# A change to a kernel

A Trainium2 kernel in raw Bass. Each change is traced through the code before it is run; then its result is given, and at the end why.

## The inputs

The reference program's inputs, by name, type and shape:

~~~text
x: float32 [6250, 128]
src: int32 [200000]
dst: int32 [200000]
edge_type_2: int32 [200000]
edge_type_64: int32 [200000]
edge_weight: float32 [200000]
L0_gnn_W_self: float32 [128, 128]
L0_gnn_b_self: float32 [128]
L0_gnn_W_msg: float32 [128, 128]
L0_gnn_b_msg: float32 [128]
L0_gnn_rel_emb: float32 [64, 128]
L1_gnn_W0: float32 [128, 128]
L1_gnn_b0: float32 [128]
L1_gnn_W1: float32 [128, 128]
L1_gnn_b1: float32 [128]
L1_gnn_attention: float32 [2, 4, 32]
L1_gnn_scale: float32 [2, 4, 32]
L1_gnn_offset: float32 [2, 4, 32]
L2_gnn_W_data: float32 [128, 128]
L2_gnn_b_data: float32 [128]
L2_gnn_W_control: float32 [128, 128]
L2_gnn_b_control: float32 [128]
L2_gnn_W_self: float32 [128, 128]
L2_gnn_b_self: float32 [128]
L3_gnn_W: float32 [128, 128]
L3_gnn_b: float32 [128]
~~~

## The kernel

This version passes the check below. Parts that the changes do not touch are left out, as marked.

~~~python
import concourse.bass as bass
from concourse import mybir
from contextlib import ExitStack
P = 128
ALU = mybir.AluOpType
ACT = mybir.ActivationFunctionType
AX = mybir.AxisListType
F32 = mybir.dt.float32
BF16 = mybir.dt.bfloat16
I32 = mybir.dt.int32
U32 = mybir.dt.uint32
U8 = mybir.dt.uint8
RMAX = bass.bass_isa.ReduceOp.max
QUAD = 4
GROUP = 16
PAIR = 4
HEADS = 4
XW = 132
REC = 16
F_W = 0
H_DL, H_SL = 2, 4
B_REL, B_TYPE, B_TS, B_TD = 12, 13, 14, 15
NTE = 50
def gnn_four_layers_kernel(nc, t, out):
# ... lines 25 to 34 left out
    BUCKETS = NT * NT
# ... lines 36 to 38 left out
    rec_d = nc.dram_tensor("records", (P * NREC, REC // 4), F32, kind="Internal").ap()
    with ExitStack() as ctx:
        def sb(name, shape, dt, c=ctx):
            return c.enter_context(nc.sbuf_tensor(name, shape, dt))
        def sem(name, c=ctx):
            return c.enter_context(nc.semaphore(name))
# ... lines 45 to 47 left out
        def twice(ap, n):
            return ap.unsqueeze(2).broadcast_to([P, n, 2])
# ... lines 50 to 69 left out
        with ExitStack() as c1:
# ... lines 71 to 75 left out
            after = sb("after", [P, P], F32, c1)
# ... lines 77 to 84 left out
            null = sb("null", [P, 8 * GROUP, REC // 4], F32, c1)
            run = sb("run", [NT, 2, 2, NT], F32, c1)
# ... lines 87 to 90 left out
            loads = sem("loads", c1)
            pads = sem("pads", c1)
            consts = sem("consts", c1)
            pool_step = sem("pool_step", c1)
            prep = sem("prep", c1)
            null_ok = sem("null_ok", c1)
            nulled = sem("nulled", c1)
            c0 = ExitStack()
# ... lines 99 to 104 left out
            with nc.Block() as block:
# ... lines 106 to 113 left out
                @block.scalar
                def _(act):
                    act.wait_ge(pads, 5)
                    for tl, name in ((ety2, "edge_type_2"), (ety64, "edge_type_64"), (ew, "edge_weight")):
                        load_edges(act, tl, name)
                @block.sync
                def _(sp):
                    sp.wait_ge(pads, 5)
                    for tl, name in ((esrc, "src"), (edst, "dst")):
                        load_edges(sp, tl, name)
                    sp.wait_ge(null_ok, 2)
                    r = rec_d.rearrange("(p c) w -> p (c w)", p=P)
                    W = REC // 4
                    step = 8 * GROUP
                    n = 0
                    for a in range(0, NREC, step):
                        b = min(a + step, NREC)
                        sp.dma_start(r[:, a * W:b * W], null[:, 0:b - a, :].rearrange("p c w -> p (c w)")).then_inc(nulled, 16)
                        n += 16
                @block.gpsimd
                def _(gp):
                    gp.iota(esrc[:, :].rearrange("p (a b) -> p a b", b=PADS), pattern=[[0, COLS // PADS], [1, PADS]],
                            base=PAD, channel_multiplier=0).then_inc(pads, 1)
                    gp.iota(edst[:, :].rearrange("p (a b) -> p a b", a=PADS), pattern=[[1, PADS], [0, COLS // PADS]],
                            base=PAD, channel_multiplier=0).then_inc(pads, 1)
                    gp.iota(iota_f[:, :], pattern=[[1, P]], base=0, channel_multiplier=0,
                            allow_small_or_imprecise_dtypes=True).then_inc(consts, 1)
                    gp.iota(iota_b[:, :], pattern=[[1, 2 * P]], base=0, channel_multiplier=0,
                            allow_small_or_imprecise_dtypes=True).then_inc(consts, 1)
                    gp.iota(bucket[:, :], pattern=[[1, NT]], base=0, channel_multiplier=NT,
                            allow_small_or_imprecise_dtypes=True).then_inc(consts, 1)
                    for m, v in ((ident_f, 0.0), (ident_b, 0.0), (earlier.rearrange("p k n -> p (k n)"), 1.0), (after, 1.0)):
                        gp.memset(m[:, :], v).then_inc(pool_step, 1)
                    gp.memset(ones_f[:, :], 1.0).then_inc(consts, 1)
                    gp.memset(zero_b[:, :], 0.0).then_inc(consts, 1)
                    gp.memset(one_b[:, :], 1.0).then_inc(consts, 1)
                    gp.memset(eps[:, 0:1], 1e-5).then_inc(consts, 1)
                    gp.memset(eps[:, 1:2], 1e-9).then_inc(consts, 1)
                    gp.wait_ge(pool_step, 4)
                    for m in (ident_f, ident_b):
                        gp.affine_select(out=m[:, :], in_=m[:, :], compare_op=ALU.not_equal, fill=1.0,
                                         base=0, pattern=[[-1, P]], channel_multiplier=1).then_inc(consts, 1)
                    gp.affine_select(out=before, in_=before, compare_op=ALU.is_gt, fill=0.0,
                                     base=0, pattern=[[-1, P]], channel_multiplier=1).then_inc(consts, 1)
                    gp.affine_select(out=after[:, :], in_=after[:, :], compare_op=ALU.is_gt, fill=0.0,
                                     base=0, pattern=[[1, P]], channel_multiplier=-1).then_inc(consts, 1)
                @block.vector
                def _(v):
# ... lines 162 to 178 left out
                    link(v.tensor_copy(rec_h[:, 0:COLS, H_SL:H_SL + 2], twice(tmp[:, :], COLS)))
# ... lines 180 to 184 left out
                    link(v.tensor_copy(ts_p[:, 0:COLS, :], twice(esrc[:, :], COLS)))
# ... lines 186 to 190 left out
                    link(v.tensor_copy(rec_h[:, 0:COLS, H_DL:H_DL + 2], twice(tmp[:, :], COLS)))
                    link(v.tensor_copy(td_b[:, 0:COLS], edst[:, :]))
                    link(v.tensor_copy(td_p[:, 0:COLS, :], twice(edst[:, :], COLS)))
# ... lines 194 to 199 left out
                    link(v.tensor_scalar(rec_8[:, 0:COLS, B_REL], ety64[:, :], 0.0, float(REL - 1), ALU.max, ALU.min))
                    v.wait_ge(consts, 12)
            c0.close()
            with ExitStack() as c2:
# ... lines 204 to 215 left out
                with nc.Block() as block:
                    @block.vector
                    def _(v):
                        def onehots(g_first, par):
                            cols = bass.ds(g_first, GROUP)
                            equal(v, hts[:, par, :, :], ts_p[:, cols, :], GROUP, NTE)
                            ins = equal(v, htd[:, par, :, :], td_p[:, cols, :], GROUP, NTE)
                            ins.then_inc(hot, 1)
                        with v.Fori(0, HN) as i:
                            for par in range(2):
                                v.wait_ge(counted, 2 * i + par + 1)
                                onehots(i * 2 * GROUP + par * GROUP, par)
                        v.wait_ge(counted, 2 * HN + 3)
                        n = [0]
                        def link(ins):
                            n[0] += 1
                            ins.then_inc(ostep, 1)
                            v.wait_ge(ostep, n[0])
                        link(v.tensor_scalar(cnti[:, :], pH[:, 0:NT], float(P - 1), None, ALU.add))
                        link(v.tensor_scalar(cnti[:, :], cnti[:, :], 7, None, ALU.logical_shift_right))
                        link(v.tensor_scalar(cnt[:, :], cnti[:, :], -1.0, 0.0, ALU.add, ALU.max))
                        link(v.tensor_tensor_scan(incl[:, :], ones_f[0:NT, 0:NT], cnt[:, :], 0.0, ALU.mult, ALU.add))
                        link(v.tensor_tensor(cnt[:, :], incl[:, :], cnt[:, :], ALU.subtract))
                        link(v.tensor_tensor(cnt[:, :], cnt[:, :], bucket[:, :], ALU.subtract))
                        v.wait_ge(tri_done, 2)
                        link(v.tensor_scalar(cnt[:, :], cnt[:, :], pB[0:NT, 0:1], float(BUCKETS - 1), ALU.add, ALU.add))
                        link(v.tensor_scalar(run[:, :, 1, :], cnt[:, :].unsqueeze(1).broadcast_to([NT, 2, NT]),
                                             float(P), None, ALU.mult))
                        link(v.tensor_copy(n_over[:, :], pB[0:1, 8:9]))
                    @block.tensor
                    def _(pe):
                        pe.matmul(pH[:, 0:NT], zero_b[:, 0:NT], zero_b[:, 0:NT], start=True, stop=False, skip_group_check=True).then_inc(counted, 2)
                        with pe.Fori(0, HN) as i:
                            for par in range(2):
                                pe.wait_ge(hot, 2 * i + par + 1)
                                for k in range(GROUP):
                                    mm = pe.matmul(pH[:, 0:NT], hts[:, par, k, 0:NT], htd[:, par, k, 0:NT], start=False, stop=False, skip_group_check=True)
                                mm.then_inc(counted, 1)
                        pe.matmul(pH[:, 0:NT], zero_b[:, 0:NT], zero_b[:, 0:NT], start=False, stop=True, skip_group_check=True).then_inc(counted, 1)
                        pe.wait_ge(ostep, 5)
                        pe.matmul(pB[0:NT, 0:1], after[0:NT, 0:NT], incl[:, NT - 1:NT], start=True, stop=True).then_inc(tri_done, 1)
                        pe.matmul(pB[0:1, 8:9], incl[:, NT - 1:NT], ones_f[0:NT, 0:1], start=True, stop=True).then_inc(tri_done, 1)
            with ExitStack() as c2:
# ... lines 259 to 309 left out
                with nc.Block() as block:
                    @block.vector
                    def _(v):
                        v.sem_inc(s_rank, DEPTH)
                        v.sem_inc(s_base, DEPTH)
                        def hot(g, par):
                            cols = bass.ds(g * GROUP, GROUP)
# ... lines 317 to 320 left out
                        def places(g, par, hf):
                            h = 2 * g + hf
                            mine = slice(hf * HALF, (hf + 1) * HALF)
                            cols = bass.ds(g * GROUP + hf * HALF, HALF)
# ... lines 325 to 343 left out
                        with v.Fori(0, NG2) as i:
                            for par in range(2):
                                g = 2 * i + par
                                for w in range(GROUP // QUAD):
                                    q = g * (GROUP // QUAD) + w
                                    v.wait_ge(s_turned, q + 1)
                                    for k in range(QUAD):
                                        col = w * QUAD + k
                                        ins = v.scalar_tensor_tensor(out=junk[:, w % 2, k, 0:(k + 1) * P], in0=pK[w % 2][:, 0:(k + 1) * P], scalar=key[:, bass.ds(g * GROUP + col, 1)],
# ... lines 353 to 394 left out
                    @block.tensor
                    def _(pe):
                        pe.sem_inc(s_look, DEPTH)
                        pe.matmul(pR[0:NT, 0:2 * P], zero_b[:, 0:NT], iota_b[:, :], start=True, stop=False, skip_group_check=True)
                        def keys_and_turn(q, w, par, g):
                            pe.wait_ge(s_rank, q + 1)
                            for k in range(QUAD):
                                col = g * GROUP + w * QUAD + k
                                for part, st in ((ts64_b, True), (td_b, False)):
                                    pe.matmul(pK[w % 2][:, k * P:(k + 1) * P], part[:, bass.ds(col, 1)].broadcast_to([P, P]), ident_b[:, :], start=st, stop=not st)
# ... lines 405 to 460 left out
                    @block.scalar
                    def _(act):
                        act.sem_inc(s_ht, DEPTH)
                        with act.Fori(0, NG2) as i:
                            for par in range(2):
                                g = 2 * i + par
                                for w in range(GROUP // QUAD):
                                    q = g * (GROUP // QUAD) + w
                                    act.wait_ge(s_turned, q + 1)
                                    act.wait_ge(s_look, q + 1)
                                    act.activation(run[:, w % 2, 0, :], pR[0:NT, 0:NT], ACT.Copy).then_inc(s_run, 1)
                                    act.activation(hT[:, w % 2, :, :].rearrange("p k n -> p (k n)"), pT[w % 2][0:NT, 0:QUAD * P], ACT.Copy).then_inc(s_ht, 1)
                        act.wait_ge(s_deg, 4)
                        act.activation(degs[:, :], degs[:, :], ACT.Sqrt).then_inc(s_deg, 1)
                        act.wait_ge(s_wt, 3)
                        act.activation(WT[:, :, :].rearrange("p w n -> p (w n)"), pK[0][:, 0:2 * P], ACT.Copy).then_inc(s_wc, 1)
                        act.activation(relT[:, :], pK[0][:, 2 * P:2 * P + REL], ACT.Copy).then_inc(s_wc, 1)
                        for j, (a, b) in enumerate(PARTS):
                            act.wait_ge(s_tp, j + 1)
                            if j >= 2:
                                act.wait_ge(s_y, j - 1)
                            act.activation(xT[:, j % 2, 0:b - a, :].rearrange("p n d -> p (n d)"), pK[j % 2][:, 0:(b - a) * P], ACT.Copy).then_inc(s_xt, 1)
                    @block.sync
                    def _(sp):
                        for j, w in enumerate(("L0_gnn_W_msg", "L0_gnn_W_self")):
                            sp.dma_start(wnat[:, j, :], t[w]).then_inc(s_load, 16)
                        sp.dma_start(wnat[0:REL, 2, :], t["L0_gnn_rel_emb"]).then_inc(s_load, 16)
                        for j, w in enumerate(("L0_gnn_b_msg", "L0_gnn_b_self")):
                            sp.dma_start(bias[:, j, :], t[w].rearrange("(a n) -> a n", a=1).broadcast_to([P, P])).then_inc(s_load, 16)
                        last = P - 1
                        assert 0 < N - last * NT < NT
                        sp.wait_ge(s_pad, 1)
                        for a, b in by_sixteens(last):
                            sp.dma_start(B[a:b, :, :], t["x"][a * NT:b * NT, :].rearrange("(p t) d -> p t d", t=NT)).then_inc(s_load, 16)
                        sp.dma_start(B[last:P, 0:N - last * NT, :], t["x"][last * NT:N, :].rearrange("(p t) d -> p t d", p=P - last)).then_inc(s_load, 16)
                    @block.gpsimd
                    def _(gp):
                        gp.memset(B[96:P, N - (P - 1) * NT:NT, :], 0.0).then_inc(s_pad, 1)
                        gp.wait_ge(nulled, 16 * -(-NREC // (8 * GROUP)))
                        for g in range(4 * NG2):
                            gp.wait_ge(s_idx, g + 1)
                            for k in range(g * HALF, (g + 1) * HALF):
                                gp.indirect_dma_start(rec_d, bass.IndirectOffsetOnAxis(ap=idx[:, k:k + 1], axis=0), rec[:, k, :], None).then_inc(s_sent[g % 2], 16)
                        gp.wait_ge(s_sent[0], 2 * NG2 * 16 * HALF)
                        gp.wait_ge(s_sent[1], 2 * NG2 * 16 * HALF)
        RC = BUCKETS + 2 * GROUP
        recs = sb("recs", [P, RC, REC // 4], F32)
        recs_h = recs[:, :, :].bitcast(BF16)
        recs_8 = recs[:, :, :].bitcast(U8)
        A = sb("A", [P, NT, XW], F32)
        X2 = sb("X2", [P, NT, 3, P], BF16)
        sl_f = sb("sl_f", [P, RC], F32)
        NI = NOV // (2 * PAIR)
        NJ = max(d for d in range(1, 9) if NI % d == 0)
        NOB = NJ * 2 * PAIR
        over = sb("over", [P, NOB, REC // 4], F32)
        over_h = over[:, :, :].bitcast(BF16)
        over_8 = over[:, :, :].bitcast(U8)
        over_rel = sb("over_rel", [P, NOB, 2], BF16)
        over_sl = over_rel[:, :, :].rearrange("p c b -> p (c b)").bitcast(F32)
        tiles = sb("tiles", [1, NOB, 2], U8)
        A1 = X[:, :, :, :].rearrange("p t s d -> p t (s d)").bitcast(F32)
        early = X2[:, :, :, :].rearrange("p t s d -> p (t s d)")
# ... lines 524 to 542 stand in the diff
        HALVES = [(0, QUAD), (QUAD, G7)]
        DV = P // HEADS
        WEIGHTS = {1: ["L1_gnn_W1", "L1_gnn_W0"], 2: ["L2_gnn_W_data", "L2_gnn_W_control"], 3: ["L2_gnn_W_self", "L3_gnn_W"], 4: []}
        BIASES = {1: ["L1_gnn_b1", "L1_gnn_b0"], 2: ["L2_gnn_b_data", "L2_gnn_b_control"], 3: ["L2_gnn_b_self", "L3_gnn_b"], 4: []}
        VECTORS = {1: ["att", "scale1", "off1", "off0"], 2: ["scale0"], 3: [], 4: []}
        USES = {1: 6, 2: 6, 3: 8, 4: 0}
        STATS = {1: 2, 2: 2, 3: 1, 4: 1}
        STEPS = {1: 18, 2: 17, 3: 5, 4: 5}
        def vector_of(name):
            if name == "att":
                return t["L1_gnn_attention"][1, :, :].rearrange("h d -> (h d)")
# ... lines 554 to 560 left out
        def tiles_of(eng, g, destination):
            return nc.values_load_multi_w_load_instructions(
                tiles[0:1, bass.ds(g * PAIR, PAIR), (1 if destination else 0):(2 if destination else 1)].rearrange("a c b -> a (c b)"),
                engines=(eng.engine,), min_val=0, max_val=NT - 1, skip_runtime_bounds_check_because="records hold tiles below NT")[1]
        def aggregate_shared(mode, name, acc):
            by_source = mode in ("relation", "typed")
            wide = 2 * P if by_source else P
            cdt = F32 if mode == "weighted" else BF16
            width = {"weighted": XW, "relation": P + 1}.get(mode, P)
            CONV = 1 if mode == "plain" else 2
            with ExitStack() as c:
                h1 = sb(f"h1{name}", [P, 2, PAIR, 2 * P if mode == "typed" else P], cdt, c)
                h2 = sb(f"h2{name}", [P, 2, PAIR, P], cdt, c)
                h3 = sb(f"h3{name}", [P, 2, PAIR, P], BF16, c) if mode == "relation" else None
                Cs = sb(f"Cs{name}", [P, 2, PAIR, wide], cdt, c)
                pC = [ps(f"pC{name}{i}", [P, PAIR, wide], c) for i in range(2)]
                pO = [ps(f"pO{name}{i}", [P, PAIR, 2 * P], c) for i in range(2)]
                s_block = sem(f"s_block{name}", c)
                s_codes = sem(f"s_codes{name}", c)
                s_h1 = sem(f"s_h1{name}", c)
                s_c = sem(f"s_c{name}", c)
                s_cs = sem(f"s_cs{name}", c)
# ... lines 583 to 589 stand in the diff
                        sl = recs_h[:, :, H_SL:H_SL + 2]
                        if mode == "relation":
                            v.memset(h3[:, :, :, :], 0.0).then_inc(s_ready, 1)
                        if mode == "weighted":
                            v.tensor_copy(sl_f[:, :], recs_h[:, :, H_SL]).then_inc(s_ready, 1)
                        if mode == "typed":
                            v.memset(acc[:, :, :], 0.0)
                            v.scalar_tensor_tensor(out=sl, in0=twice(recs_8[:, :, B_TYPE], RC), scalar=float(P), in1=sl,
                                                   op0=ALU.mult, op1=ALU.add).then_inc(s_ready, 1)
                        if mode == "plain":
                            v.scalar_tensor_tensor(out=sl, in0=twice(recs_8[:, :, B_TYPE], RC), scalar=-float(P), in1=sl,
# ... lines 601 to 607 stand in the diff
                            if mode == "weighted":
                                v.tensor_copy(over_sl[:, :], over_h[:, :, H_SL]).then_inc(s_codes, 1)
                            if mode == "typed":
                                v.scalar_tensor_tensor(out=osl, in0=twice(over_8[:, :, B_TYPE], NOB), scalar=float(P), in1=osl,
                                                       op0=ALU.mult, op1=ALU.add).then_inc(s_codes, 1)
                            v.tensor_copy(tiles[:, :, :], over_8[0:1, :, B_TS:B_TD + 1]).then_inc(s_codes, 1)
                            v.wait_ge(s_codes, o * CONV + CONV)
                            apart(v)
                        def hot(g, at, par):
                            v.wait_ge(s_c, g + 1)
                            these = bass.ds(at, PAIR)
                            if mode == "weighted":
                                v.tensor_tensor(h2[:, par, :, :], iota_f[:, :].unsqueeze(1).broadcast_to([P, PAIR, P]),
                                                over_h[:, these, H_DL].unsqueeze(2).broadcast_to([P, PAIR, P]), ALU.is_equal)
                                for k in range(PAIR):
                                    ins = v.tensor_scalar(h1[:, par, k, :], iota_f[:, 0:P], over_sl[:, bass.ds(at + k, 1)],
                                                          over[:, bass.ds(at + k, 1), F_W], ALU.is_equal, ALU.mult)
                            else:
                                equal(v, h2[:, par, :, :], over_h[:, these, H_DL:H_DL + 2], PAIR, P)
                                if mode == "relation":
# ... lines 628 to 633 stand in the diff
                                hot(2 * (o * NJ + j) + par, j * (2 * PAIR) + par * PAIR, par)
                        def add(o, j):
                            for par in range(2):
                                g = 2 * (o * NJ + j) + par
                                bs = tiles_of(v, 2 * j + par, by_source)
                                v.wait_ge(s_o, g + 3)
                                for k in range(PAIR):
                                    v.wait_ge(s_acc, (g + 2) * PAIR + k)
                                    dst = acc[:, bass.ds(bs[k], 1), 0:width].rearrange("p a w -> p (a w)")
                                    v.tensor_tensor(dst, dst, pO[par][:, k, 0:width], ALU.add).then_inc(s_acc, 1)
# ... lines 644 to 649 stand in the diff
                                        hots(o, j + 1)
                                    add(o, j)
                            with v.If((o * NJ + NJ - 1) * (2 * PAIR) < count):
                                add(o, NJ - 1)
                        with v.If(0 < count):
                            block_of_chunks(0)
                            with v.If(NOB < count):
# ... lines 657 to 662 stand in the diff
                        def evacuate(g, par):
# ... lines 664 to 673 stand in the diff
                                    for par in range(2):
                                        evacuate(2 * i + par, par)
                        with act.If(0 < count):
                            block_of_chunks(0)
                            with act.If(NOB < count):
# ... lines 679 to 684 stand in the diff
                        pe.sem_inc(s_o, DEPTH)
                        def table(g, par):
                            pe.wait_ge(s_h1, g + 1)
                            pe.wait_ge(s_cs, g + 1)
                            for k in range(PAIR):
                                if by_source:
                                    mm = pe.matmul(pC[par][:, k, 0:P], h1[:, par, k, 0:P], h2[:, par, k, :], start=True, stop=True)
                                    if mode == "relation":
                                        mm = pe.matmul(pC[par][:, k, P:2 * P], h3[:, par, k, :], h2[:, par, k, :], start=True, stop=True)
                                    else:
                                        mm = pe.matmul(pC[par][:, k, P:2 * P], h1[:, par, k, P:2 * P], h2[:, par, k, :], start=True, stop=True)
# ... lines 696 to 699 left out
                        def block_of_chunks(o):
                            pe.wait_ge(s_codes, o * CONV + CONV)
                            apart(pe)
                            with pe.Fori(0, NJ) as j:
                                i = o * NJ + j
                                with pe.If(i * (2 * PAIR) < count):
                                    table(2 * i, 0)
                                    table(2 * i + 1, 1)
                                    for par in range(2):
# ... lines 709 to 711 left out
                                        pe.wait_ge(s_acc, g * PAIR + PAIR)
                                        for k in range(PAIR):
                                            o_k = pO[par][:, k, 0:XW if mode == "weighted" else P]
                                            if mode == "relation":
                                                pe.matmul(pO[par][:, k, P:P + 1], Cs[:, par, k, P:2 * P], one_b[:, :], start=True, stop=True)
                                            if mode == "weighted":
                                                mm = pe.matmul(o_k, Cs[:, par, k, :], A[:, bass.ds(As[k], 1), :].rearrange("p a w -> p (a w)"), start=True, stop=True)
                                            else:
                                                for s in range(3):
                                                    mm = pe.matmul(o_k, Cs[:, par, k, 0:P], X[:, bass.ds(As[k], 1), s, :].rearrange("p a w -> p (a w)"),
                                                                   start=(s == 0), stop=(s == 2 and not by_source))
                                                if mode == "relation":
                                                    for s in range(3):
                                                        mm = pe.matmul(o_k, Cs[:, par, k, P:2 * P], relx[:, s, :], start=False, stop=(s == 2))
                                                if mode == "typed":
                                                    for s in range(3):
                                                        mm = pe.matmul(o_k, Cs[:, par, k, P:2 * P], X2[:, bass.ds(As[k], 1), s, :].rearrange("p a w -> p (a w)"),
                                                                       start=False, stop=(s == 2))
                                        mm.then_inc(s_o, 1)
                        with pe.If(0 < count):
                            block_of_chunks(0)
                            with pe.If(NOB < count):
                                with pe.Fori(1, NI // NJ) as o:
                                    with pe.If(o * NOB < count):
                                        block_of_chunks(o)
        def aggregate_own(mode, name, acc, k):
            by_source = mode in ("relation", "typed")
# ... lines 739 to 743 left out
            NHB = 4 if mode == "relation" else 2
            nW, nV = len(WEIGHTS[k]), len(VECTORS[k])
            with ExitStack() as c:
                h1 = sb(f"g1{name}", [P, NHB, most, H * P], cdt, c)
                if mode == "relation":
# ... lines 749 to 755 left out
                rel_t = sb(f"rel_t{name}", [REL, P], F32, c) if mode == "relation" else None
# ... lines 757 to 759 left out
                if mode == "relation":
# ... lines 761 to 777 left out
                if mode == "relation":
# ... lines 779 to 791 left out
                s_rel, s_relm = [sem(f"{n}{name}", c) if mode == "relation" else None for n in ("t_rel", "t_relm")]
                s_blank = sem(f"t_blank{name}", c) if mode == "relation" else None
# ... lines 794 to 813 left out
                with nc.Block() as block:
                    @block.sync
                    def _(sp):
                        for j, w in enumerate(WEIGHTS[k]):
                            sp.dma_start(wnat[:, j, :], t[w]).then_inc(s_load, 16)
                        for j, b in enumerate(BIASES[k]):
                            sp.dma_start(bsrc[:, j, :], t[b].rearrange("(a n) -> a n", a=1).broadcast_to([3, P])).then_inc(s_load, 16)
                        for j, b in enumerate(VECTORS[k]):
                            sp.dma_start(vec[:, j, :], vector_of(b).rearrange("(a n) -> a n", a=1).broadcast_to([P, P])).then_inc(s_load, 16)
                        if k == 4:
                            last = P - 1
                            held = N - last * NT
                            sent = 0
                            for m in range(NB):
                                lo, hi = m * G7, (m + 1) * G7
                                sp.wait_ge(s_new, m + 1)
                                for a, b in by_sixteens(last):
                                    sp.dma_start(out[a * NT:b * NT, :].rearrange("(p t) d -> p t d", t=NT)[:, lo:hi, :], B[a:b, lo:hi, :]).then_inc(s_out, 16)
                                    sent += 16
                                if lo < held:
                                    hi = min(hi, held)
                                    sp.dma_start(out[last * NT + lo:last * NT + hi, :].rearrange("(p t) d -> p t d", p=1), B[last:P, lo:hi, :]).then_inc(s_out, 16)
                                    sent += 16
                            sp.wait_ge(s_out, sent)
                    @block.vector
                    def _(v):
                        v.sem_inc(s_taken, 1)
                        if mode == "relation":
                            v.memset(h3, 0.0).then_inc(s_blank, 1)
                            v.wait_ge(s_blank, 1)
                        def make(i, q):
                            Q = i * NQ + q
                            if mode == "relation":
# ... lines 847 to 853 left out
                            own = bass.DynSlice(cut[q] * NT + b, n, NT) if by_source else bass.ds(b * NT + cut[q], n)
                            if mode == "weighted":
                                v.tensor_tensor(h2[:, par, 0:n, :], iota_f[:, :].unsqueeze(1).broadcast_to([P, n, P]),
                                                recs_h[:, own, H_DL].unsqueeze(2).broadcast_to([P, n, P]), ALU.is_equal)
                                for j in range(n):
                                    ch = b * NT + cut[q] + j
                                    ins = v.tensor_scalar(h1[:, par, j, :], iota_f[:, 0:P], sl_f[:, bass.ds(ch, 1)],
                                                          recs[:, bass.ds(ch, 1), F_W], ALU.is_equal, ALU.mult)
                            else:
                                equal(v, h2[:, par, 0:n, :], recs_h[:, own, H_DL:H_DL + 2], n, P)
                                if mode == "relation":
                                    equal(v, h3[:, par, 0:n, 0:64], rel_p[:, own, :], n, 64)
# ... lines 866 to 872 left out
                        def take(i):
                            dst = acc[:, bass.ds(i, 1), 0:(XW if mode == "weighted" else P)].rearrange("p a w -> p (a w)")
# ... lines 875 to 877 left out
                            else:
                                if mode == "relation":
                                    v.wait_ge(s_relm, i + 1)
                                    v.wait_ge(s_total, 2 * i + 1)
                                    degree = acc[:, bass.ds(i, 1), P]
# ... lines 883 to 912 left out
                        def node(m, tl, q):
# ... lines 914 to 957 left out
                            At, Bt = acc[:, T, 0:P], B[:, T, :]
                            at = (tl, q)
                            if k == 1:
                                if at == (0, 1):
                                    final_rows()
                                    step(v.tensor_scalar(sd[:, :], acc[:, T, P], 1.0, None, ALU.max))
# ... lines 964 to 980 left out
                                if at == (4, 2):
                                    v.wait_ge(s_read, pn(m, 6))
                                    step(v.tensor_tensor(sqr[:, :, :], A[:, T, 0:P], vector(0), ALU.mult))
# ... lines 984 to 986 left out
                                if at == (4, 4):
                                    after()
                                    step(v.scalar_tensor_tensor(out=A[:, T, P:XW], in0=m4[:, :, :], scalar=0.2, in1=m4[:, :, :], op0=ALU.mult, op1=ALU.max))
# ... lines 990 to 1007 left out
                            if k == 2:
                                if at == (0, 1):
                                    final_rows()
                                    step(v.tensor_scalar(v4[:, :, :], acc[:, T, P:XW], 1e-30, None, ALU.max))
# ... lines 1012 to 1052 left out
                            if k == 3:
                                for u, (when, hf) in enumerate((((0, 7), 0), ((1, 5), 1))):
                                    lo, hi = HALVES[hf]
                                    if at == when:
# ... lines 1057 to 1059 left out
                                        dst = acc[:, m * G7 + lo:m * G7 + hi, 0:P]
# ... lines 1061 to 1092 left out
                        def batch(o, m):
                            for tl in range(G7):
# ... lines 1095 to 1103 left out
                                if mode == "relation":
# ... lines 1105 to 1115 left out
                    @block.scalar
                    def _(act):
                        act.sem_inc(s_cs, PRE)
                        def weights():
                            if nW:
                                act.wait_ge(s_written, 1)
                                act.activation(WT[:, :, :], pN[:, 0:nW, :], ACT.Copy).then_inc(s_read, 1)
                        def node(m, tl, q):
# ... lines 1124 to 1137 left out
                            def turned(use, hf):
                                lo, hi = HALVES[hf]
                                act.wait_ge(s_written, pn(m, use + 1))
                                act.activation(xT[:, 0:hi - lo, :], pN[:, 0:hi - lo, :], ACT.Copy).then_inc(s_read, 1)
# ... lines 1142 to 1144 left out
                            if k == 1:
# ... lines 1146 to 1149 left out
                                for hf, (a, b, d) in enumerate((((2, 1), (2, 4), (2, 7)), ((3, 2), (3, 5), (4, 0)))):
# ... lines 1151 to 1153 left out
                                    if (tl, q) == b:
                                        act.wait_ge(s_written, pn(m, 3 * hf + 2))
                                        act.activation(A[:, m * G7 + lo:m * G7 + hi, 0:P], pN[:, 0:hi - lo, :], ACT.Relu).then_inc(s_read, 1)
# ... lines 1157 to 1164 left out
                            if k == 2:
# ... lines 1166 to 1179 left out
                                for u, (at, dst, hf) in enumerate((((3, 4), X, 0), ((3, 7), X2, 0), ((4, 5), X, 1), ((5, 0), X2, 1))):
# ... lines 1181 to 1183 left out
                                    if (tl, q) == at:
                                        act.wait_ge(s_written, pn(m, use + 1))
                                        act.activation(dst[:, Th, 0, :], pN[:, 0:hi - lo, :], ACT.Copy).then_inc(s_high, 1)
                                    if (tl, q) == (at[0] + (at[1] + 2) // NQ, (at[1] + 2) % NQ):
                                        act.wait_ge(s_read, pn(m, use + 1))
                                        act.activation(dst[:, Th, 1, :], sqr[:, 0:hi - lo, :], ACT.Copy).then_inc(s_mid, 1)
                            if k == 3:
                                if (tl, q) == (0, 1):
                                    act.activation(W1[:, :, :], B[:, m * G7:(m + 1) * G7, :], ACT.Copy).then_inc(s_old, 1)
# ... lines 1193 to 1213 left out
                        def batch(o, m):
                            for tl in range(G7):
                                i = o * G7 + tl
                                for u in range(U):
# ... lines 1218 to 1220 left out
                                    act.activation(Cs[:, u % 2, 0:n, :], pC[u % 2][:, 0:n, :], ACT.Copy).then_inc(s_cs, 1)
# ... lines 1222 to 1228 left out
                        def relations(i):
                            act.wait_ge(s_o, (i + 1) * U + PRE)
                            act.activation(rel_t[:, :], pR[0:REL, 0:P], ACT.Copy).then_inc(s_rel, 1)
# ... lines 1232 to 1240 left out
                    def _(pe):
# ... lines 1242 to 1356 left out
                        def relations(i):
                            pe.wait_ge(s_rel, i + 1)
# ... lines 1359 to 1370 left out
        def softmax_weights():
            with ExitStack() as c:
# ... lines 1373 to 1378 left out
                with nc.Block() as block:
                    @block.vector
                    def _(v):
                        v.tensor_reduce(gm[:, 0, :], q.rearrange("p t h -> p h t"), AX.X, ALU.max).then_inc(s_gm, 1)
                        v.memset(A1[:, :, 0:XW], 0.0)
                        v.wait_ge(s_gp, 1)
                        v.tensor_tensor(q, q, gm[:, 1, :].unsqueeze(1).broadcast_to([P, NT, HEADS]), ALU.subtract).then_inc(s_e, 1)
                        v.wait_ge(s_ex, 1)
                        h = A[:, :, 0:P].rearrange("p t (h d) -> p t h d", h=HEADS)
                        v.tensor_tensor(h, h, q.unsqueeze(3).broadcast_to([P, NT, HEADS, DV]), ALU.mult).then_inc(s_e, 1)
                    @block.gpsimd
                    def _(gp):
                        gp.wait_ge(s_gm, 1)
                        gp.partition_all_reduce(gm[:, 1, :], gm[:, 0, :], P, RMAX).then_inc(s_gp, 1)
                    @block.scalar
                    def _(act):
                        act.wait_ge(s_e, 1)
                        act.activation(q, q, ACT.Exp).then_inc(s_ex, 1)
        def split_states():
            with ExitStack() as c:
# ... lines 1399 to 1403 left out
                with nc.Block() as block:
                    @block.vector
                    def _(v):
                        def third(m):
                            v.wait_ge(s_x1, m + 1)
                            v.tensor_tensor(X[:, m * G7:(m + 1) * G7, 2, :], rest[:, m % 2, :, :], X[:, m * G7:(m + 1) * G7, 1, :], ALU.subtract).then_inc(s_x2, 1)
                        for m in range(NB):
                            T = slice(m * G7, (m + 1) * G7)
                            v.wait_ge(s_x0, m + 1)
                            if m >= 2:
                                v.wait_ge(s_x2, m - 1)
                            v.tensor_tensor(rest[:, m % 2, :, :], A[:, T, 0:P], X[:, T, 0, :], ALU.subtract).then_inc(s_r, 1)
                            if m >= 1:
                                third(m - 1)
                        third(NB - 1)
                    @block.scalar
                    def _(act):
                        for m in range(NB):
                            T = slice(m * G7, (m + 1) * G7)
                            act.activation(X[:, T, 0, :], A[:, T, 0:P], ACT.Copy).then_inc(s_x0, 1)
                            if m >= 1:
                                act.wait_ge(s_r, m)
                                act.activation(X[:, (m - 1) * G7:m * G7, 1, :], rest[:, (m - 1) % 2, :, :], ACT.Copy).then_inc(s_x1, 1)
                        act.wait_ge(s_r, NB)
                        act.activation(X[:, (NB - 1) * G7:NB * G7, 1, :], rest[:, (NB - 1) % 2, :, :], ACT.Copy).then_inc(s_x1, 1)
# ... lines 1429 to 1458 left out
~~~

## The check

Each version is built for the chip and then run in the instruction-level simulator with its race detector on. The run must end, and the outputs must be finite and agree with the reference within bounds. A version can fail by a data race, a semaphore race, a deadlock, NaN or inf, wrong values, a read of memory that it has not written, or a refusal by the build. The simulator fills memory that was never written with NaN and refuses most reads of bytes that still belong to an earlier tile.

## Change 1, to the kernel above

~~~diff
--- before.py
+++ after.py
@@ -524,19 +524,6 @@
         rel_p = early[:, 0:2 * RC].rearrange("p (c b) -> p c b", b=2)
         spare = early[:, 2 * RC:]
         records = rec_d.rearrange("(p c) w -> p c w", p=P)
-        with ExitStack() as c1:
-            s_recs = sem("s_recs", c1)
-            s_rel = sem("s_relp", c1)
-            with nc.Block() as block:
-                @block.sync
-                def _(sp):
-                    sp.dma_start(recs[:, :, :], records[:, 0:RC, :]).then_inc(s_recs, 16)
-                @block.vector
-                def _(v):
-                    v.memset(A[:, :, :], 0.0).then_inc(s_rel, 1)
-                    v.wait_ge(s_recs, 16)
-                    v.tensor_copy(rel_p, twice(recs_8[:, :, B_REL], RC)).then_inc(s_rel, 1)
-                    v.wait_ge(s_rel, 2)
         G7 = max(d for d in range(1, 9) if NT % d == 0)
         NB = NT // G7
         NQ = 8
@@ -583,7 +570,17 @@
                 s_o = sem(f"s_o{name}", c)
                 s_acc = sem(f"s_acc{name}", c)
                 s_ready = sem(f"s_ready{name}", c)
+                s_recs, s_clear = [sem(n, c) if mode == "relation" else None for n in ("s_recs", "s_clear")]
+                MIDDLE = RC // 2
                 with nc.Block() as block:
+                    if mode == "relation":
+                        @block.sync
+                        def _(sp):
+                            sp.wait_ge(s_block, 16)
+                            sp.dma_start(recs[:, :, :], records[:, 0:RC, :]).then_inc(s_recs, 16)
+                        @block.gpsimd
+                        def _(gp):
+                            gp.memset(acc[:, :, :], 0.0).then_inc(s_clear, 1)
                     @block.vector
                     def _(v):
                         v.sem_inc(s_acc, 2 * PAIR)
@@ -601,7 +598,8 @@
                                                    op0=ALU.mult, op1=ALU.add).then_inc(s_ready, 1)
                         v.wait_ge(s_ready, 1)
                         def codes(o):
-                            v.wait_ge(s_block, o * 16 + 16)
+                            if not isinstance(o, int):
+                                v.wait_ge(s_block, o * 16 + 16)
                             osl = over_h[:, :, H_SL:H_SL + 2]
                             if mode == "relation":
                                 v.tensor_copy(over_rel[:, :, :], twice(over_8[:, :, B_REL], NOB)).then_inc(s_codes, 1)
@@ -628,6 +626,7 @@
                                     equal(v, h3[:, par, :, 0:64], over_rel[:, these, :], PAIR, 64)
                                 ins = equal(v, h1[:, par, :, :], over_h[:, these, H_SL:H_SL + 2], PAIR, 2 * P if mode == "typed" else P)
                             ins.then_inc(s_h1, 1)
+                        v.wait_ge(s_block, 16)
                         count = v.value_load(n_over[0:1, 0:1], min_val=0, max_val=NOV)
                         def hots(o, j):
                             for par in range(2):
@@ -644,6 +643,8 @@
                         def block_of_chunks(o):
                             codes(o)
                             hots(o, 0)
+                            if mode == "relation" and isinstance(o, int):
+                                v.wait_ge(s_clear, 1)
                             with v.Fori(0, NJ - 1) as j:
                                 with v.If((o * NJ + j) * (2 * PAIR) < count):
                                     with v.If((o * NJ + j + 1) * (2 * PAIR) < count):
@@ -657,6 +658,11 @@
                                 with v.Fori(1, NI // NJ) as o:
                                     with v.If(o * NOB < count):
                                         block_of_chunks(o)
+                        if mode == "relation":
+                            v.wait_ge(s_clear, 1)
+                            v.wait_ge(s_recs, 16)
+                            v.tensor_copy(rel_p[:, 0:MIDDLE, :], twice(recs_8[:, 0:MIDDLE, B_REL], MIDDLE)).then_inc(s_ready, 1)
+                            v.wait_ge(s_ready, 2)
                     @block.scalar
                     def _(act):
                         act.sem_inc(s_cs, DEPTH)
@@ -664,10 +670,12 @@
                             act.wait_ge(s_c, g + 3)
                             act.wait_ge(s_o, g + 1)
                             act.activation(Cs[:, par, :, :], pC[par][:, :, :], ACT.Copy).then_inc(s_cs, 1)
+                        act.dma_start(over[:, :, :], records[:, BUCKETS:BUCKETS + NOB, :]).then_inc(s_block, 16)
                         count = act.value_load(n_over[0:1, 0:1], min_val=0, max_val=NOV)
                         def block_of_chunks(o):
-                            act.wait_ge(s_acc, 2 * PAIR + o * NOB)
-                            act.dma_start(over[:, :, :], records[:, bass.ds(o * NOB + BUCKETS, NOB), :]).then_inc(s_block, 16)
+                            if not isinstance(o, int):
+                                act.wait_ge(s_acc, 2 * PAIR + o * NOB)
+                                act.dma_start(over[:, :, :], records[:, bass.ds(o * NOB + BUCKETS, NOB), :]).then_inc(s_block, 16)
                             with act.Fori(0, NJ) as j:
                                 i = o * NJ + j
                                 with act.If(i * (2 * PAIR) < count):
@@ -679,6 +687,10 @@
                                 with act.Fori(1, NI // NJ) as o:
                                     with act.If(o * NOB < count):
                                         block_of_chunks(o)
+                        if mode == "relation":
+                            act.wait_ge(s_recs, 16)
+                            act.activation(rel_p[:, MIDDLE:RC, :], twice(recs_8[:, MIDDLE:RC, B_REL], RC - MIDDLE), ACT.Copy).then_inc(s_ready, 1)
+                            act.wait_ge(s_ready, 2)
                     @block.tensor
                     def _(pe):
                         pe.sem_inc(s_c, DEPTH)
~~~

### Trace

1. Hunks in order.
 - Hunk 1 removes the block that cleared `A` on the vector engine, loaded `recs` on sync, and filled `rel_p`. Its semaphores `s_recs` and `s_relp` go too.
 - Hunk 2 adds `s_recs`, `s_clear` and `MIDDLE`. In relation mode it adds a sync load of `recs` behind `s_block`, and a gpsimd memset of `acc`.
 - Hunk 3 keeps the `s_block` wait in `codes` for register `o` only.
 - Hunk 4 puts `v.wait_ge(s_block, 16)` before `value_load`.
 - Hunk 5 adds `v.wait_ge(s_clear, 1)` after the first `hots(o, 0)`.
 - Hunk 6 adds the vector half of `rel_p`, an increment of `s_ready`, and a wait for 2.
 - Hunk 7 issues the first `over` DMA from scalar at once, and limits the `s_acc` wait and the later DMA to register `o`.
 - Hunk 8 adds the scalar half of `rel_p`, an increment of `s_ready`, and a wait for 2.

2. Hunk 1: the removed waits were `s_recs` 16 and `s_rel` 2. Who now writes `A`, `recs` and `rel_p`? `acc[:, :, :]` is written whole by gpsimd in relation mode; the call that binds `acc` is left out, though the old clearing of `A` suggests that it is `A`. `recs` is written whole by the sync DMA. `rel_p` gets `0:MIDDLE` from vector and `MIDDLE:RC` from scalar, which together cover all RC columns. Typed mode keeps its own `v.memset(acc[:, :, :], 0.0)`, and `softmax_weights` still clears `A1`. No byte loses its writer on the printed lines.

3. First `over` load. Scalar runs `act.dma_start(over..., records[:, BUCKETS:BUCKETS + NOB, :]).then_inc(s_block, 16)` with no wait. Who wrote `records`? Sync's null fill, which gpsimd waits for on `nulled`, and then the scatter, whose block ends with `gp.wait_ge(s_sent[0], ...)` and the same wait for `s_sent[1]`. Readers of `over`: `codes(0)` comes after `v.wait_ge(s_block, 16)`, now placed earlier and outside the `If`, so it is also consumed when count is 0. `tiles`, `over_rel` and the rest are vector outputs behind `s_codes`.

4. Second `over` load, `o = 1`: `act.wait_ge(s_acc, 2 * PAIR + NOB)` with PAIR 4 means 8 + NOB. Vector preloads 8 and adds one per overflow chunk, so the full value needs all NOB adds of block 0. The last reads of `over` in `hot` come before the last of those adds in vector's stream, with `s_h1`, the table matmuls and `s_o` between them. Vector then waits for `1 * 16 + 16 = 32`, which takes both DMAs in full. Could two DMAs share the count in flight? The second is issued only after adds that follow vector's wait for 16, hence after the first has landed. Sync's wait for 16 is therefore met by the first DMA alone.

5. `acc` clear against the adds. gpsimd memset increments `s_clear` to 1; vector waits for `s_clear` 1 inside `block_of_chunks(0)`, before the `Fori` that holds `add`. The tail `add(o, NJ - 1)` and later blocks follow in the same stream. With count 0 the wait before hunk 6's copy still orders it. Only relation mode builds this semaphore, and both waits sit under `mode == "relation"`. `acc` is SBUF, so gpsimd may write it.

6. Operands. The scalar copy reads bytes of `recs_8` through `twice(...)`, shape [P, RC - MIDDLE, 2], and writes bf16 in SBUF. ACTIVATE takes SBUF operands, and the vector copy is the old one cut in half. `rel_p` lives in `X2`; the printed matmul that reads `X2` is under `mode == "typed"`, so nothing in this block reads it beside the writes. Both halves wait for `s_recs` 16, which is the full DMA increment. The two halves are disjoint.

7. Does scalar's half reach its place without a cycle? Sync needs `s_block` 16, scalar issued that DMA before its loops, and neither final wait is needed by the tensor engine. Vector's and scalar's `s_recs` waits depend on sync only. There is no cycle.

8. `s_ready` in relation mode. The increments are:
 - vector's `v.memset(h3...).then_inc(s_ready, 1)`;
 - vector's `v.tensor_copy(rel_p[:, 0:MIDDLE, :] ...).then_inc(s_ready, 1)`;
 - scalar's `act.activation(rel_p[:, MIDDLE:RC, :] ...).then_inc(s_ready, 1)`.
 
 The total is 3. The waits are vector for 1, vector for 2, and scalar for 2. Which increment takes the count from 1 to 2? Vector's copy and scalar's copy both start from `s_recs` 16 with nothing between them. If scalar finishes first, `v.wait_ge(s_ready, 2)` passes while vector's own copy may still be running; if vector finishes first, `act.wait_ge(s_ready, 2)` passes while scalar's is running. So neither wait names a certain event.

9. Is the early wait also exposed? `v.wait_ge(s_ready, 1)` should mean that h3 is clear. Scalar reaches its increment after its `If` blocks. With count above 0 it has waited on `s_c` for tensor work that needs vector's `s_h1`, hence after the memset. With count 0 it skips all that, and only `s_recs` and `s_block` precede its increment; neither depends on vector. In that path scalar's increment could meet vector's wait for 1. Whether count is 0 in the check is not printed.

10. Does the block's end make the ambiguity harmless? `softmax_weights` and `split_states` end with vector work that no printed wait follows, so the end of a block appears to join the engines, and the `rel_p` values should be right for the next block. That spares the data, not the wait itself: value 2 of `s_ready` can come from either of two unordered increments. The printed multi-engine counters differ in kind: sync and scalar wait for `pads` 5, a pooled count, rather than a value one short of the total reached by either of two rivals.

11. Weighing. Buffers, first loads, the second `over` block and the clear all close on printed waits. Values would be expected to be right, and no hang appears. What stands out is `s_ready`: two unordered increments after 1, total 3, and both engines waiting for 2. This is present on every schedule as a wait that different increments can meet, so a detector of semaphore races should report it first. The doubt left is how strictly the detector treats a wait after which nothing in the block reads the data.

Verdict before the run: it fails with a semaphore race (chance of passing: 24 in 100).

### Result

The version failed with a semaphore race.

~~~text
SemaphoreRace: DVE (I-7528) increments semaphore 140:s_ready0 from 2 to 3 and is not ordered after Activation (I-8257)'s wait for it >= 2, which can be met by Activation (I-7637) (incremented it to 2) and also by this update: on hardware the wait may pass after either.
~~~

## Trying a fix

Step 8 found it: the vector copy is DVE I-7528 (2 to 3), the scalar copy Activation I-7637 (to 2), and I-8257 is `act.wait_ge(s_ready, 2)`. Each engine needs its own count; waiting for 3 would leave step 9's exposure of `v.wait_ge(s_ready, 1)`.

~~~diff
--- before.py
+++ after.py
@@ -571,5 +571,5 @@
                 s_acc = sem(f"s_acc{name}", c)
                 s_ready = sem(f"s_ready{name}", c)
-                s_recs, s_clear = [sem(n, c) if mode == "relation" else None for n in ("s_recs", "s_clear")]
+                s_recs, s_clear, s_half = [sem(n, c) if mode == "relation" else None for n in ("s_recs", "s_clear", "s_half")]
                 MIDDLE = RC // 2
                 with nc.Block() as block:
@@ -690,6 +690,6 @@
                         if mode == "relation":
                             act.wait_ge(s_recs, 16)
-                            act.activation(rel_p[:, MIDDLE:RC, :], twice(recs_8[:, MIDDLE:RC, B_REL], RC - MIDDLE), ACT.Copy).then_inc(s_ready, 1)
-                            act.wait_ge(s_ready, 2)
+                            act.activation(rel_p[:, MIDDLE:RC, :], twice(recs_8[:, MIDDLE:RC, B_REL], RC - MIDDLE), ACT.Copy).then_inc(s_half, 1)
+                            act.wait_ge(s_half, 1)
                     @block.tensor
                     def _(pe):
~~~

In relation mode `s_ready` is then raised only by vector on the printed lines: the memset to 1 and, after the wait for 1, the copy to 2. `s_half` has one increment and one wait, both on scalar. The new risks are one more semaphore and a fault that the race hid. The block's end must still join both engines before `rel_p` is read, as step 10 expects. The remaining doubt is modest. Chance of passing: 88 in 100.

The patched version passed the check.

The pass confirms that the reported race is gone and that the check met no second fault behind it; the patched version was not run on a chip. The count-0 exposure is not there in the patched version, since scalar no longer increments `s_ready` on the printed lines. The patch cures the fault: both halves still run on their own engines, and each final wait can be met only once its own engine's copy is done. "Each engine needs its own count" is stricter than the rule: with one semaphore and both final waits at the full 3, the reported race would be gone too, and only the exposure of `v.wait_ge(s_ready, 1)` on the count-0 path speaks for separate semaphores.

## Why change 1 failed

The deciding rule is in the message: a wait must not be one that either of two unordered increments can meet. An increment that a wait did not count, and that could meet it in place of one that it counted, is safe only when it is ordered after the wait, or after the increments that the wait counted. Vector's increment from 2 to 3 is ordered neither after scalar's wait for 2 nor after scalar's own increment to 2, which that wait counted.

Before the change `s_ready` had one increment on each mode's printed path, and the removed block's `s_rel` was raised twice, both by vector, with a wait for the full 2.

Whether a chip would be harmed is unclear. A wait could pass before its own copy lands, but its effect depends on what joins the engines at the block's end, which the printed lines do not show. The bytes and values written are the same either way.

The trace in hindsight. The forecast was right. Step 8 decided it, and its total of 3 holds. Step 11 placed the fault in `s_ready`, as the run reported. Step 10 rested on a guess that the block's end joins the engines, and step 2 on the left-out call that binds `acc`. Step 9's second exposure, scalar meeting `v.wait_ge(s_ready, 1)` when count is 0, was not shown by the message; the patched version does not have it, since scalar no longer increments `s_ready` on the printed lines. The result settles the doubt about the detector's strictness: it refuses the wait although no printed line of the block reads the data after it.

To carry over. When work is split over two engines that both increment one semaphore, add up all its increments and compare the total with each waited value; a wait short of the total is safe only where each increment that it did not count, and that could meet it in place of one that it counted, is ordered after the wait, or after the increments that it counted. Where either of two unordered increments can meet it, it is a race, even where the data would be right.
